# A change to a kernel

A Trainium2 kernel in Tile. Each change is traced through the code before it is run; then its result is given, and at the end why.

## The inputs

From the reference program:

~~~python
kernel_name = 'mk_sandwich_d1_jaxref_r8_e9f66d'
~~~

The reference program's inputs, by name, type and shape:

~~~text
L0_attn_x: float32 [1, 2048, 256]
L0_attn_wq_codes: float32 [256, 2048]
L0_attn_wq_scales: float32 [8, 2048]
L0_attn_bq: float32 [2048]
L0_attn_wk_codes: float32 [256, 2048]
L0_attn_wk_scales: float32 [8, 2048]
L0_attn_bk: float32 [2048]
L0_attn_wv_codes: float32 [256, 2048]
L0_attn_wv_scales: float32 [8, 2048]
L0_attn_bv: float32 [2048]
L0_attn_wo_codes: float32 [2048, 256]
L0_attn_wo_scales: float32 [64, 256]
L0_attn_bo: float32 [256]
L0_ffn_Wr: float32 [256, 8]
L0_ffn_Wg: float32 [8, 256, 176]
L0_ffn_Wu: float32 [8, 256, 176]
L0_ffn_Wd: float32 [8, 176, 256]
~~~

## The kernel

This version passes the check below. Parts that the changes do not touch are left out, as marked.

~~~python
from contextlib import ExitStack
import concourse.bass as bass
import concourse.tile as tile
from concourse import bass_isa, mybir
from concourse.masks import make_identity
from concourse._compat import with_exitstack
F32 = mybir.dt.float32
F32R = mybir.dt.float32r
BF = mybir.dt.bfloat16
HP = mybir.dt.float16
I32 = mybir.dt.int32
U32 = mybir.dt.uint32
AF = mybir.ActivationFunctionType
ALU = mybir.AluOpType
AX = mybir.AxisListType
PSUM = bass.MemoryType.PSUM
DRAM = bass.MemoryType.DRAM
S = 2048
D = 256
NH = 16
F = NH * 128
NT = S // 128
E = 8
I = 176
EI = E * I
NCH = EI // 128
EPS = 1e-5
ISQ = 1.0 / 128.0 ** 0.5
XS = 1024.0
PS = 16384.0
NX = 21
@with_exitstack
def sandwich(
    ctx: ExitStack,
# ... lines 35 to 49 left out
    wg: bass.AP,
    wu: bass.AP,
    wd: bass.AP,
    sel8: bass.AP,
    out: bass.AP,
):
    nc = tc.nc
    const = ctx.enter_context(tc.tile_pool(name="const", bufs=1))
    dram = ctx.enter_context(tc.tile_pool(name="dram", bufs=1, space=DRAM))
    ot_d = [dram.tile([128, 2, NH, 2, 256], HP, name=f"ot_d{b}") for b in range(4)]
    nhalf = const.tile([128, 4], F32)
    nc.gpsimd.memset(nhalf, -0.5)
    bT = const.tile([128, 3, NH], F32)
    bqs = const.tile([128, 2, NH], F32)
    sig = const.tile([128, 4, 3], F32)
    ssc = const.tile([128, 2], F32)
    sgv = const.tile([128, 1], F32)
    def rstd_of(mv, n, pool):
        v = pool.tile([128, n], F32, name="ln_v")
        nc.vector.tensor_scalar(v, mv[:, :, 1], EPS, None, ALU.add)
        r = pool.tile([128, n], F32, name="ln_r")
        nc.gpsimd.tensor_tensor(r, v, nhalf[:, :n], ALU.pow)
        return r
    manual = ctx.enter_context(tc.manual_schedule())
    ident = const.tile([128, 128], F32)
    iota8 = const.tile([128, 8], F32)
    one3 = const.tile([3, 128], F32)
    bvT = bT[:, 2]
    bv3 = const.tile([128, NH, 3], BF)
    rst = const.tile([128, 2, E], F32)
    rw = const.tile([128, 2, 2, E], F32R)
    res = const.tile([128, 2, NH], F32)
    def tail_consts(i):
        if i == 0:
            nc.sync.dma_start(out=rst, in_=wr.rearrange("(kc p) e -> p kc e", p=128))
            nc.gpsimd.iota(iota8, [[1, 8]], base=0, channel_multiplier=0,
                           allow_small_or_imprecise_dtypes=True)
        else:
            nc.gpsimd.tensor_copy(bv3[:, :, 0], bvT)
            nc.gpsimd.tensor_tensor(res[:, 0], bvT, bv3[:, :, 0], ALU.subtract)
            nc.gpsimd.tensor_copy(bv3[:, :, 1], res[:, 0])
            nc.gpsimd.tensor_tensor(res[:, 1], res[:, 0], bv3[:, :, 1], ALU.subtract)
            nc.gpsimd.tensor_copy(bv3[:, :, 2], res[:, 1])
            nc.gpsimd.tensor_copy(rw[:, 0], rst)
            nc.gpsimd.tensor_tensor(rw[:, 1], rst, rw[:, 0].bitcast(F32), ALU.subtract)
    small = ctx.enter_context(tc.tile_pool(name="small", bufs=4))
    proj_ctx = ExitStack()
    xpool = proj_ctx.enter_context(tc.tile_pool(name="xT", bufs=1, side="right"))
    xnT = xpool.tile([128, NT, 4, 128], HP)
    wpool = proj_ctx.enter_context(tc.tile_pool(name="w", bufs=2, side="right"))
    stage = proj_ctx.enter_context(tc.tile_pool(name="stage", bufs=1, side="right"))
    W = {}
    raw = {}
    def load_w(p, which, piece):
# ... lines 104 to 107 left out
        }[which]
        cols = bass.ts(p, 256)
        if piece == 0:
            raw[(p, which)] = (
                stage.tile([128, 2, 256], F32, name="st_s"),
                stage.tile([128, 2, 256], F32, name="st_c"),
            )
        sc, cd = raw[(p, which)]
        if piece < 4:
            sv = scales.rearrange("(kc b) n -> b kc n", b=4)
            nc.gpsimd.dma_start(
                out=sc[32 * piece : 32 * piece + 32],
                in_=sv[piece : piece + 1, :, cols].to_broadcast([32, 2, 256]),
            )
        else:
            kc = piece - 4
            nc.gpsimd.dma_start(out=cd[:, kc], in_=codes[bass.ts(kc, 128), cols])
    def weight_steps(h, t):
        if h % 2 == 1:
            v_at, p = 3, (h + 3) // 2
        else:
            v_at, p = None, h // 2 + 1
        if p >= NH // 2:
            return
        if h == 0:
# ... lines 133 to 137 left out
            done = {5: "v", 13: "k"}
        elif v_at is None:
            plan = {i: ("k", (i,)) for i in range(6)}
            plan.update({8 + i: ("q", (i,)) for i in range(6)})
            done = {7: "k", 15: "q"}
        else:
            plan = {v_at + i: ("v", (i,)) for i in range(6)}
            done = {v_at + 7: "v"}
        if h == 1 and t == 1:
            dequant(1, "q")
        if t in plan:
# ... lines 149 to 153 left out
    IX = {"q": 0, "k": 1, "v": 2}
    def scale_s(which):
        f = sig[:, 2, IX[which] : IX[which] + 1]
        ps, sc, cd = raw[(0, which)]
        nc.scalar.activation(sc, ps, AF.Copy, scale=f)
        raw[(0, which)] = (sc, cd)
    def dequant(p, which):
        sc, cd = raw.pop((p, which))
        f = sig[:, 2, IX[which] : IX[which] + 1]
        if p > 0:
            nc.gpsimd.tensor_scalar(sc, sc, f, 1.0, ALU.mult, ALU.mult)
        w = wpool.tile([128, 2, 256], BF, name="w" + which)
        nc.gpsimd.tensor_tensor(w, cd, sc, ALU.mult)
        W[(p, which)] = w
    psA = ctx.enter_context(tc.tile_pool(name="psA", bufs=1, space=PSUM))
    psS = ctx.enter_context(tc.tile_pool(name="psS", bufs=3, space=PSUM))
    def s_pair():
        return psS.tile([128, 2, 512], F32, name="s", tag="s", bufs=3)
    kqv = ctx.enter_context(tc.tile_pool(name="kqv", bufs=2))
    soft_ctx, pt_ctx = ExitStack(), ExitStack()
    K = {}
    Q = {}
    V = {}
    pending = []
    def flush():
        while pending:
            pending.pop(0)()
    def proj_psum(tag):
        if tag == "s":
            return s_pair()[:, 0]
        return psA.tile([128, 512], F32, name="pj", tag=tag)
    KP = {}
    def kq_tile(which, h, b):
        if which == "q":
            return kqv.tile([128, 2, 512], HP, name="qT", bufs=3)
        if b % 2 == 0:
            KP[h] = kqv.tile([128, 2, 2, 512], HP, name="kT", tag="x", bufs=NX)
        return KP[h][:, b % 2]
    def proj_qk(which, h, b, tag="pj", wide=None):
        w = W[(h // 2, which)]
        bias = bqs[:, IX[which], h : h + 1]
        ps = proj_psum(tag)
        col = bass.ts(h % 2, 128)
        n = 0
        for kc in range(2):
            for hl in range(2):
                nc.tensor.matmul(
                    ps, w[:, kc, col], xnT[:, 4 * b : 4 * b + 4, hl * 2 + kc, :],
                    start=(n == 0), stop=(n == 3),
                )
                n += 1
        t = kq_tile(which, h, b)
        if wide is None:
            nc.scalar.activation(t[:, 0, :], ps, AF.Identity, bias=bias)
            pending.append(lambda: nc.vector.scalar_tensor_tensor(
                t[:, 1, :], ps, bias, t[:, 0, :], ALU.add, ALU.subtract
            ))
        else:
            t32 = wide.tile([128, 512], F32, name="t32")
            nc.scalar.activation(t32, ps, AF.Identity, bias=bias)
            nc.gpsimd.tensor_copy(t[:, 0, :], t32)
            nc.gpsimd.tensor_tensor(t[:, 1, :], t32, t[:, 0, :], ALU.subtract)
        (Q if which == "q" else K)[(h, b)] = t
    def proj_v(p, t0, n, tag="pj", wide=None):
        w = W[(p, "v")]
        ps = proj_psum(tag)
        for j in range(n):
            i = 0
            for kc in range(2):
                for hl in range(2):
                    nc.tensor.matmul(
                        ps[:, bass.ts(j, 256)], xnT[:, t0 + j, hl * 2 + kc, :],
                        w[:, kc, :], start=(i == 0), stop=(i == 3),
                    )
                    i += 1
        if t0 % 4 == 0:
            V[(p, t0 // 4)] = kqv.tile([128, 2, 4, 256], HP, name="v", tag="x", bufs=NX)
        v = V[(p, t0 // 4)]
        sl = slice(t0 % 4, t0 % 4 + n)
        psv = ps[:, : n * 256].rearrange("p (t d) -> p t d", d=256)
        if wide is None:
            nc.scalar.copy(v[:, 0, sl, :], psv)
            pending.append(lambda: nc.vector.tensor_tensor(
                v[:, 1, sl, :], psv, v[:, 0, sl, :], ALU.subtract
            ))
        else:
            t32 = wide.tile([128, 512], F32, name="t32")[:, : n * 256].rearrange(
                "p (t d) -> p t d", d=256
            )
            nc.scalar.copy(t32, psv)
            nc.gpsimd.tensor_copy(v[:, 0, sl, :], t32)
            nc.gpsimd.tensor_tensor(v[:, 1, sl, :], t32, v[:, 0, sl, :], ALU.subtract)
# ... lines 246 to 249 left out
    with tc.tile_pool(name="start", bufs=4) as st:
        xv = x.rearrange("b (c p t) d -> p (b c) t d", p=128, t=4)
        xts = [st.tile([128, 4, D], F32, name="xt") for c in range(4)]
        s8 = st.tile([8, 2, 128], F32, bufs=1)
        smax = st.tile([128, 3, 128], F32, bufs=1)
        b48 = st.tile([48, 128], F32, bufs=1)
        sc8 = st.tile([8, 3, 256], F32, bufs=1)
# ... lines 257 to 270 left out
        ):
            nc.gpsimd.dma_start(out=sc8[:, i], in_=scales[:, 0:256])
            cd = st.tile([128, 2, 256], F32, name="cd0", bufs=3)
# ... lines 274 to 277 left out
        for q in range(4):
            hs = slice(4 * q, 4 * q + 4)
            wc = kqv.tile([128, 4, D], F32, name="woc", tag="x", bufs=NX)
            nc.sync.dma_start(out=wc, in_=co[:, hs])
            ws = kqv.tile([128, 4, D], F32, name="wos", tag="x", bufs=NX)
# ... lines 283 to 290 left out
        def scale_bcast(which, ps):
            i, cd = cds[which]
            for kc in range(2):
                nc.tensor.matmul(
                    ps[:, bass.ts(kc, 256)], s8[:, kc], sc8[:, i], start=True, stop=True
                )
            sc = st.tile([128, 2, 256], F32, name="sc0", bufs=3)
            raw[(0, which)] = (ps.rearrange("p (k n) -> p k n", k=2), sc, cd)
        sm = st.tile([128, 8], F32, bufs=1)
        t3 = st.tile([3, 6], F32, bufs=1)
        sgp = {}
        def sig_bias():
            ps = psA.tile([128, 512], F32, name="bps", tag="pj")
            nc.tensor.transpose(ps[:, :48], b48, ident[:48, :48])
            sgp["b"] = ps
        def sig_local():
            ps = sgp["b"][:, :48].rearrange("p (i h) -> p i h", i=3)
            nc.vector.tensor_reduce(
                sm[:, 3:5], ps[:, 0:2], AX.X, ALU.max, apply_absolute_value=True
            )
            nc.vector.scalar_tensor_tensor(
                sm[:, 0:2], sm[:, 3:5], 1.0 / XS, sm[:, 0:2], ALU.mult, ALU.max
            )
            nc.vector.tensor_copy(bT, ps)
        def sig_rows():
            ps = psA.tile([128, 512], F32, name="smt", tag="pj")
            nc.tensor.transpose(ps[:3, :128], sm[:, 0:3], ident)
            sgp["t"] = ps
        def sig_pow():
            nc.vector.tensor_reduce(t3[:, 0:1], sgp["t"][:3, :128], AX.X, ALU.max)
            nc.vector.tensor_scalar(t3[:, 1:2], t3[:, 0:1], 1e-30, None, ALU.max)
            nc.vector.tensor_scalar(
                t3.bitcast(I32)[:, 2:3], t3.bitcast(I32)[:, 1:2], 0x7F800000, None,
                ALU.bitwise_and,
            )
            nc.vector.tensor_scalar(t3[:, 3:6], ident[:3, :3], t3[:, 2:3], None, ALU.mult)
            ps = psA.tile([128, 512], F32, name="sgb", tag="pj")
            nc.tensor.matmul(ps[:, :3], one3, t3[:, 3:6], start=True, stop=True)
            sgp["s"] = ps
        def sig_all():
            nc.vector.tensor_scalar(sig[:, 0], sgp["s"][:, :3], 0.125, None, ALU.mult)
            nc.vector.reciprocal(sig[:, 1], sig[:, 0])
            nc.vector.tensor_scalar(sig[:, 2], sig[:, 1], 1.0 / XS, None, ALU.mult)
        def sig_rest():
            for i in range(2):
                nc.vector.tensor_scalar(
                    bqs[:, i], bT[:, i], sig[:, 1, i : i + 1], None, ALU.mult
                )
            nc.vector.scalar_tensor_tensor(
                ssc[:, 0:1], sig[:, 0, 0:1], ISQ, sig[:, 0, 1:2], ALU.mult, ALU.mult
            )
            nc.vector.tensor_scalar(ssc[:, 1:2], ssc[:, 0:1], -1.0, None, ALU.mult)
        mvs, rs, nbs, xns, xps = {}, {}, {}, {}, {}
        def ln0_stats(c, between=None):
            mvs[c] = st.tile([128, 4, 2], F32, name="mv")
            bs = st.tile([128, 4, 6], F32, name="bs")
# ... lines 347 to 352 left out
            v = st.tile([128, 4], F32, name="v0")
# ... lines 354 to 356 left out
            rs[c] = st.tile([128, 4], F32, name="r0")
            nc.gpsimd.tensor_tensor(rs[c], v, nhalf, ALU.pow)
        def ln0_nb(c):
            nbs[c] = st.tile([128, 4], F32, name="nb0")
            nc.vector.scalar_tensor_tensor(
                nbs[c], mvs[c][:, :, 0], -1.0, rs[c], ALU.mult, ALU.mult
            )
        def ln0_norm(c, eng):
            xns[c] = st.tile([128, 4, D], F32, name="xn", bufs=4)
            for t in range(4):
                r = rs[c][:, t : t + 1]
                if eng is nc.scalar:
# ... lines 369 to 371 left out
                    )
                else:
                    eng.tensor_scalar(
                        xns[c][:, t, :], xts[c][:, t, :], mvs[c][:, t, 0:1], r,
                        ALU.subtract, ALU.mult,
                    )
        def ln0_tr(c):
            xps[c] = s_pair()
            for t in range(4):
                for kc in range(2):
                    nc.tensor.transpose(
                        xps[c][:, kc, bass.ts(t, 128)], xns[c][:, t, bass.ts(kc, 128)], ident
                    )
        def xn_part(c, hl):
            return xnT[:, 4 * c : 4 * c + 4, 2 * hl : 2 * hl + 2, :].rearrange(
                "p t k q -> p k t q"
            )
        def ln0_high(c):
            nc.scalar.copy(
                xn_part(c, 0), xps[c].rearrange("p k (t q) -> p k t q", q=128)
            )
        def ln0_low(c):
            nc.vector.tensor_tensor(
                xn_part(c, 1), xps[c].rearrange("p k (t q) -> p k t q", q=128),
                xn_part(c, 0), ALU.subtract,
            )
# ... lines 398 to 412 left out
        scale_bcast("v", psA.tile([128, 512], F32, name="scv", tag="pv"))
# ... lines 414 to 435 left out
        dequant(0, "v")
        proj_qk("q", 0, 0, "pv")
        flush()
        ln0_low(3)
        proj_qk("k", 0, 1, "s")
        flush()
        proj_qk("k", 0, 2)
        proj_qk("k", 0, 3, "pv")
        flush()
    pt = pt_ctx.enter_context(tc.tile_pool(name="pt", bufs=2, reuse_waits="tile"))
    soft = soft_ctx.enter_context(tc.tile_pool(name="soft", bufs=2, reuse_waits="tile"))
    PT, PTL = {}, {}
    def scores_half(h, t, half, m):
        q = Q[(h, t // 4)]
        qc = bass.ts(t % 4, 128)
        s = s_pair()
        for j in range(2):
            k = K[(h, 2 * half + j)]
            nc.tensor.matmul(s[:, j, :], q[:, 0, qc], k[:, 0, :], start=True, stop=False)
            nc.tensor.matmul(s[:, j, :], q[:, 0, qc], k[:, 1, :], start=False, stop=False)
        for j in range(2):
            k = K[(h, 2 * half + j)]
            nc.tensor.matmul(s[:, j, :], q[:, 1, qc], k[:, 0, :], start=False, stop=True)
        nc.vector.tensor_reduce(m[:, half : half + 1], s, AX.XY, ALU.max)
        return s
    def negmax(m):
        nc.vector.tensor_scalar(
            m[:, 2:3], m[:, 0:1], m[:, 1:2], ssc[:, 1:2], ALU.max, ALU.mult
        )
    def softmax(pair, m):
        p = soft.tile([128, S], F32, name="p")
        for i, s in enumerate(pair):
            nc.scalar.activation(
                p[:, bass.ts(i, 1024)], s,
                AF.Exp, bias=m[:, 2:3], scale=ssc[:, 0:1], accum_out=m[:, 3 + i : 4 + i],
            )
        return p
    def recip(m):
        nc.vector.tensor_scalar(
            m[:, 5:6], m[:, 3:4], m[:, 4:5], 1.0 / PS, ALU.add, ALU.mult
        )
        nc.vector.reciprocal(m[:, 6:7], m[:, 5:6])
    def high_part(h, t, m, p):
        ph = kqv.tile([128, S], HP, name="ph", tag="x", bufs=NX)
        nc.scalar.activation(ph, p, AF.Copy, scale=m[:, 6:7])
        if t % 4 == 0:
            PT[(h, t // 4)] = pt.tile([128, 4, 16, 128], HP, name="pth")
        nc.sync.dma_start_transpose(
            out=PT[(h, t // 4)][:, t % 4], in_=ph
        )
        return ph
    LOW = {}
    def low_half(half, h, t, m, p, ph):
        if half == 0:
            LOW[(h, t)] = kqv.tile([128, S], HP, name="pl", tag="x", bufs=NX)
        pl = LOW[(h, t)]
        cs = bass.ts(half, 1024)
        nc.vector.scalar_tensor_tensor(
            pl[:, cs], p[:, cs], m[:, 6:7], ph[:, cs], ALU.mult, ALU.subtract
        )
        if half == 1:
            if t % 4 == 0:
                PTL[(h, t // 4)] = pt.tile([128, 4, 16, 128], HP, name="ptl")
            nc.sync.dma_start_transpose(
                out=PTL[(h, t // 4)][:, t % 4], in_=LOW.pop((h, t))
            )
    pvps = {}
    def halves(t):
        return t.rearrange("p (f q) -> p f q", f=2)
    PV_ORDER = [(c, i) for c in range(16) for i in (0, 1)]
    PV_ORDER += [(c, 2) for c in range(16)]
    def pv_part(h, b, e):
        if e == 0:
            pvps[(h, b)] = psA.tile([128, 512], F32, name="pv")
        ps = pvps[(h, b)]
        dc = bass.ts(h % 2, 128)
        for n in range(6 * e, 6 * e + 6):
            c, i = PV_ORDER[n]
            d = (PTL if i == 2 else PT)[(h, b)]
            nc.tensor.matmul(
                ps, V[(h // 2, c // 4)][:, i % 2, c % 4, dc], d[:, :, c, :],
                start=(n == 0), stop=(n == 47),
            )
        if e == 7:
            if (h, b) == (NH - 1, 3):
                o = kqv.tile([128, 2, 2, 256], HP, name="o_last", tag="x", bufs=NX)
                ps2 = halves(ps)
                nc.scalar.activation(o[:, :, 0, :], ps2, AF.Copy, scale=1.0 / PS)
                nc.vector.scalar_tensor_tensor(
                    o[:, :, 1, :], ps2, 1.0 / PS, o[:, :, 0, :], ALU.mult, ALU.subtract
                )
            else:
                o = soft.tile([128, 2, 2, 256], HP, name="o", bufs=1)
                t32 = soft.tile([128, 512], F32, name="t32")
                nc.scalar.activation(t32, ps, AF.Copy, scale=1.0 / PS)
                nc.gpsimd.tensor_copy(o[:, :, 0, :], halves(t32))
                nc.gpsimd.tensor_tensor(
                    o[:, :, 1, :], halves(t32), o[:, :, 0, :], ALU.subtract
                )
            nc.gpsimd.dma_start(
                out=ot_d[b][:, :, h].rearrange("p f l q -> p f (l q)"),
                in_=o.rearrange("p f l q -> p f (l q)"),
            )
    QK = {0: ("q", 0, 1), 2: ("k", 1, 0), 4: ("q", 0, 2), 6: ("k", 1, 1),
          8: ("q", 0, 3), 10: ("k", 1, 2), 12: ("q", 1, 0), 14: ("k", 1, 3)}
    LASTQ = {0: 1, 1: 2, 4: 3}
    def fill(h, t):
        p = h // 2
        if h == 0 and t < 6:
            proj_v(0, 4 + 2 * t, 2, "pv")
        if h == NH - 1:
            if t in LASTQ:
                proj_qk("q", h, LASTQ[t], wide=soft)
        elif t in QK:
            kind, dh, b = QK[t]
            if h + dh < NH:
                proj_qk(kind, h + dh, b, wide=soft)
        elif h % 2 == 0:
            if t in (3, 5) and h > 0:
                proj_v(p, 12 + (t - 3) // 2, 1, wide=soft)
            elif t == 7 and h > 0:
                proj_v(p, 14, 2, wide=soft)
            elif t >= 9 and p + 1 < NH // 2:
                proj_v(p + 1, (t - 9) // 2, 1, wide=soft)
        elif p + 1 < NH // 2:
            proj_v(p + 1, 4 + t // 2, 1, wide=soft)
    def pv_unit(u):
        n, e = divmod(u - PVLAG, 8)
        if 0 <= n < 4 * NH:
            pv_part(n // 4, n % 4, e)
    def dequant_wo(j):
        sc, cd = wo_raw[j // 2]
        if j % 4 == 0:
            wo.append(kqv.tile([128, 8, D], BF, name="wo", tag="x", bufs=NX))
        hs = slice(2 * (j % 4), 2 * (j % 4) + 2)
        rs = slice(2 * (j % 2), 2 * (j % 2) + 2)
        nc.gpsimd.tensor_tensor(wo[j // 4][:, hs], cd[:, rs], sc[:, rs], ALU.mult)
    def bias_row():
        pb = psA.tile([128, 512], F32, name="pb", tag="pj")
        for h in range(NH):
            nc.tensor.matmul(
                pb[:3, :D], bv3[:, h, :], wo[h // 8][:, h % 8, :],
                start=(h == 0), stop=(h == NH - 1),
            )
        b3 = small.tile([3, D], F32, name="b3", bufs=1)
        nc.scalar.copy(b3, pb[:3, :D])
        return b3
    def bias_row2(b3):
        pb2 = psA.tile([128, 512], F32, name="pb2", tag="pj")
        nc.tensor.matmul(pb2[:, :D], one3, b3, start=True, stop=True)
        nc.vector.tensor_copy(crow, pb2[:, :D])
    def split_piece(dst, stg, on_pool):
        nc.scalar.copy(dst[0], stg)
        eng = nc.gpsimd if on_pool else nc.vector
        eng.tensor_tensor(dst[1], stg, dst[0].bitcast(F32), ALU.subtract)
    gu_raw = {}
    def load_gu(src, i, pool, tag, bufs, eng=None):
        kc, eh = divmod(i, 2)
        stg = pool.tile([128, 4, I], F32, name="gu_raw", tag=tag, bufs=bufs)
        (eng or nc.sync).dma_start(
            out=stg,
            in_=src.rearrange("e (kc p) i -> kc p e i", p=128)[kc][:, 4 * eh : 4 * eh + 4],
        )
        return stg
    def split_gu(dst, i, stg, on_pool):
        kc, eh = divmod(i, 2)
        cs = slice(64 * eh, 64 * eh + 64)
        split_piece(
            (dst[:, 0, kc, :, cs], dst[:, 1, kc, :, cs]),
            stg.rearrange("p e i -> p (e i)").rearrange("p (r c) -> p c r", c=NCH), on_pool,
        )
    OIN = {}
    def load_oi(b, half, j, tag="x", eng=None):
        oi = kqv.tile(
            [128, 4, 2, 256], HP, name="oi", tag=tag, bufs=NX
        )
        (eng or nc.sync).dma_start(
            out=oi.rearrange("p h l q -> p (h l q)"),
            in_=ot_d[b][:, half, 4 * j : 4 * j + 4].rearrange("p h l q -> p (h l q)"),
        )
        OIN[(b, half, j)] = oi
    PVLAG = 13
    NS = NH * NT
    prev = None
    gw, crow, brow = None, None, None
    gst = {}
    AT, MV, XT, CT = {}, {}, {}, {}
    OPS = {}
    def aux_psum(shape, dtype, name, tag):
        if tag == "s":
            return psS.tile(shape, dtype, name=name + "_s", tag="s", bufs=3)
        return psA.tile(shape, dtype, name=name, tag=tag)
    def op_mm(b, half, js, tag="pj", part=3):
        if js[0] == 0:
            if half == 0:
                AT[b] = kqv.tile([128, 4, D], F32, name="at", tag="x", bufs=NX)
                MV[b] = small.tile([128, 4, 2], F32, name="mv")
        first = (0, 3) if part == 2 else (0,)
        last = (part, 3)
        if js[0] in first:
            OPS[(b, half)] = aux_psum([128, 2, D], F32, "op", tag)
        ps = OPS[(b, half)]
        for j in js:
            oi = OIN.pop((b, half, j))
            for t in range(2):
                for hh in range(4):
                    for hl in range(2):
                        nc.tensor.matmul(
                            ps[:, t], oi[:, hh, hl, bass.ts(t, 128)],
                            wo[j // 2][:, 4 * (j % 2) + hh, :],
                            start=(j in first and t == 0 and hh == 0 and hl == 0),
                            stop=(j in last and t == 1 and hh == 3 and hl == 1),
                        )
        at = AT[b]
        tt = slice(2 * half, 2 * half + 2)
        cb = crow.unsqueeze(1).to_broadcast([128, 2, D])
        if js[-1] == 3:
            add = at[:, tt] if part == 2 else cb
            nc.vector.scalar_tensor_tensor(
                at[:, tt], ps, sig[:, 0, 2:3], add, ALU.mult, ALU.add,
            )
            stats(at, MV[b], 2 * half, 2 * half + 2)
        elif js[-1] == part:
            nc.scalar.activation(at[:, tt], ps, AF.Copy, scale=sig[:, 0, 2:3])
            nc.gpsimd.tensor_tensor(at[:, tt], at[:, tt], cb, ALU.add)
    def op_pass(b, half, tag="pj"):
        op_mm(b, half, (0, 1, 2, 3), tag)
    def stats(src, mv, t0, t1):
        bs = small.tile([128, 4, 6], F32, name="bs")
        for t in range(t0, t1):
            nc.vector.bn_stats(bs[:, t], src[:, t, :])
        for t in range(t0, t1):
            nc.vector.bn_aggr(mv[:, t, :], bs[:, t])
    def norm(dst, src, mv, r):
        for t in range(4):
            nc.vector.tensor_scalar(
                dst[:, t, :], src[:, t, :], mv[:, t, 0:1], r[:, t : t + 1],
                ALU.subtract, ALU.mult,
            )
    R1, R2, MV2 = {}, {}, {}
    def ln_a(b):
        R1[b] = rstd_of(MV[b], 4, small)
    def ln_b1(b):
        norm(AT[b], AT[b], MV[b], R1[b])
        nc.vector.tensor_tensor(X1[b], AT[b], X1[b], ALU.add)
    def ln_b2(b):
        MV2[b] = small.tile([128, 4, 2], F32, name="mv2")
        stats(X1[b], MV2[b], 0, 4)
        R2[b] = rstd_of(MV2[b], 4, small)
    def ln_c(b):
        norm(AT[b], X1[b], MV2[b], R2[b])
    X1 = {}
    XV = x.rearrange("b (c p t) d -> p (b c) t d", p=128, t=4)
    GW_LOAD = {2: 0, 4: 1, 6: 2, 8: 3}
    GW_SPLIT = {5: 0, 7: 1, 9: 2, 11: 3}
    OI_LOAD = {
        3: (0, 1, 0), 5: (0, 1, 1), 7: (0, 1, 2), 9: (1, 0, 0), 10: (1, 0, 1),
        12: (0, 0, 3), 13: (0, 1, 3), 14: (1, 0, 2),
    }
    OI_USE = {
        5: (0, (0,)), 6: (0, (1,)), 7: (0, (2,)), 8: (1, (0,)), 9: (1, (1,)), 10: (1, (2,)),
        14: (0, (3,)), 15: (1, (3,)),
    }
    def early(t):
        nonlocal crow, brow
        if t == 7:
            crow = small.tile([128, D], F32, name="crow", bufs=1)
            brow = kqv.tile([128, D], F32, name="brow", tag="x", bufs=NX)
            nc.sync.dma_start(out=brow, in_=bo.partition_broadcast(128))
        if t == 9:
            gst["b3"] = bias_row()
        if t == 11:
            bias_row2(gst.pop("b3"))
        if t == 13:
            nc.gpsimd.tensor_tensor(crow, crow, brow, ALU.add)
        if t in (8, 10, 12):
            load_oi(0, 0, t // 2 - 4, eng=nc.scalar)
    def late(t):
        nonlocal gw
        if t == 5:
            proj_ctx.close()
            rp = ctx.enter_context(tc.tile_pool(name="gw", bufs=1, side="right"))
            gw = rp.tile([128, 2, 2, NCH, 128], F32R)
        if t in OI_USE:
            op_mm(0, *OI_USE[t], "pj", 2)
        if t in GW_SPLIT:
            split_gu(gw, GW_SPLIT[t], gst.pop(GW_SPLIT[t]), True)
        if t in GW_LOAD:
            i = GW_LOAD[t]
            gst[i] = load_gu(wg, i, kqv, "x", NX, nc.scalar)
        if t in OI_LOAD:
            load_oi(*OI_LOAD[t], eng=nc.scalar)
        if t == 11:
            X1[0] = kqv.tile([128, 4, D], F32, name="x1_0", tag="x", bufs=NX)
            nc.scalar.dma_start(out=X1[0], in_=XV[:, 0])
    defer = False
    prev2 = None
    for g in range(NS + 2):
        h, t = divmod(g, NT)
        live = g < NS
        if live:
            m = small.tile([128, 8], F32, name="m", bufs=6)
            s0 = scores_half(h, t, 0, m)
            if g == 0:
                proj_v(0, 0, 2)
                proj_v(0, 2, 2, "pv")
        if prev is not None:
            recip(prev[2])
        if prev2 is not None:
            low_half(1, *prev2)
        flush()
        if defer:
            pv_unit(2 * g - 1)
            defer = False
        pv_unit(2 * g)
        if prev is not None:
            prev = (*prev, high_part(*prev))
# ... lines 753 to 758 left out
        prev2 = prev
        first = live and (2 * g + 1 - PVLAG) % 8 == 0
        if not first:
            pv_unit(2 * g + 1)
        if live:
            fill(h, t)
        if first and h == NH - 1:
            defer = True
        elif first:
            pv_unit(2 * g + 1)
        if live:
            prev = (h, t, m, p)
        else:
            prev = None
        if live:
            weight_steps(h, t)
        if h == 0 and t in (8, 9):
            tail_consts(t - 8)
        if 7 <= g < 15:
            dequant_wo(g - 7)
        if h == NH - 2:
            early(t)
        if h == NH - 1:
            late(t)
        if g == NS:
            ln_a(0)
        if g == NS + 1:
            load_oi(1, 0, 3)
            ust = [load_gu(wu, 0, kqv, "x", NX)]
            ust += [load_gu(wu, i, kqv, "x", NX) for i in range(1, 4)]
            ln_b1(0)
    UEND = 2 * (NS + 2)
    def tr(b, kc, tag="pj"):
        xn = AT[b]
        if kc == 0 and b == 0:
            XT[b] = [
                kqv.tile([128, 2, 512], F32R, name="xT0", tag="x", bufs=NX)
                for _ in range(2)
            ]
        elif kc == 0:
            xt = tl.tile([128, 2, 2, 512], F32R, name="xT", bufs=2)
            XT[b] = [xt[:, 0], xt[:, 1]]
        xh, xl = XT[b]
        ps = aux_psum([128, 512], F32, "trp", tag)
        for t in range(4):
            nc.tensor.transpose(ps[:, bass.ts(t, 128)], xn[:, t, bass.ts(kc, 128)], ident)
        nc.scalar.copy(xh[:, kc], ps)
        nc.vector.tensor_tensor(xl[:, kc], ps, xh[:, kc].bitcast(F32), ALU.subtract)
    LGT, LG, CW = {}, {}, {}
    def router_a(b, tag="pj"):
        xT = XT[b]
        ps = aux_psum([8, 512], F32, "rp", tag)
        n = 0
        for kc in range(2):
            for a, w in ((0, 0), (1, 0), (0, 1)):
                nc.tensor.matmul(
                    ps, rw[:, w, kc, :], xT[a][:, kc, :], start=(n == 0), stop=(n == 5)
                )
                n += 1
        if b == 0:
            LGT[b] = kqv.tile([8, 512], F32, name="lgT0", tag="x", bufs=NX)
        else:
            LGT[b] = tl.tile([8, 512], F32, name="lgT", tag="sg", bufs=3)
        nc.scalar.copy(LGT[b], ps)
    def router_b(b, tag="pj"):
        ps = aux_psum([128, 4, 8], F32, "lgp", tag)
        for t in range(4):
            nc.tensor.transpose(ps[:, t], LGT[b][:, bass.ts(t, 128)], ident[:8, :8])
        lg = small.tile([128, 4, 8], F32, name="lg", bufs=1)
        nc.vector.tensor_copy(lg, ps)
        mx = small.tile([128, 4, 8], F32, name="mx", bufs=1)
        ix = small.tile([128, 4, 8], U32, name="ix", bufs=1)
        for t in range(4):
            nc.vector.max(mx[:, t, :], lg[:, t, :])
        for t in range(4):
            nc.vector.max_index(ix[:, t, :], mx[:, t, :], lg[:, t, :])
        d12 = small.tile([128, 4, 2], F32, name="d12", bufs=1)
        nc.vector.tensor_tensor(d12[:, :, 0], mx[:, :, 0], mx[:, :, 1], ALU.subtract)
        nc.vector.tensor_tensor(d12[:, :, 1], mx[:, :, 1], mx[:, :, 0], ALU.subtract)
        w12 = small.tile([128, 4, 2], F32, name="w12", bufs=1)
        nc.scalar.activation(w12, d12, AF.Sigmoid)
        ixf = small.tile([128, 4, 2], F32, name="ixf", bufs=1)
        nc.vector.tensor_copy(ixf, ix[:, :, 0:2])
        LG[b] = (ixf, w12)
    def router_c(b):
        ixf, w12 = LG.pop(b)
        cw = small.tile([128, 2, 4, 8], F32, name="cw", bufs=1)
        sh = [128, 2, 4, 8]
        io = iota8.unsqueeze(1).unsqueeze(1).to_broadcast(sh)
        nc.vector.tensor_tensor(
            cw, io, ixf.rearrange("p t j -> p j t").unsqueeze(3).to_broadcast(sh),
            ALU.is_equal,
        )
        nc.vector.tensor_tensor(
            cw, cw, w12.rearrange("p t j -> p j t").unsqueeze(3).to_broadcast(sh), ALU.mult
        )
        cx = tl.tile([128, 4, 8, 16], F32, name="cx", tag="sg", bufs=3)
        sx = [128, 4, 8, 16]
        nc.vector.tensor_tensor(
            cx, cw[:, 0].unsqueeze(3).to_broadcast(sx), cw[:, 1].unsqueeze(3).to_broadcast(sx),
            ALU.add,
        )
        CW[b] = cx
    CU = {}
    def router_d(b, tag="pj"):
        cx = CW.pop(b)
        pc = aux_psum([128, 512], F32, "pct", tag)
        for t in range(4):
            nc.tensor.transpose(
                pc[:, bass.ts(t, 128)], cx[:, t].rearrange("p e r -> p (e r)"), ident
            )
        CU[b] = tl.tile([128, 512], F32, name="cu", bufs=2)
        nc.scalar.copy(CU[b], pc)
    HS, DPS = {}, {}
    def gate_up(b, c):
        xT = XT[b]
        ps = psS.tile([128, 2, 512], F32, name="gup", tag="s", bufs=3)
        for i, w in enumerate((gw, uw)):
            n = 0
            for kc in range(2):
# ... lines 879 to 884 left out
        sg = tl.tile([128, 512], F32, name="sg", bufs=3)
        cu = CU[b]
        cg = tl.tile([128, 512], F32, name="cg", bufs=2)
        hh = tl.tile([128, 2, 512], F32R, name="hh", bufs=3)
        ends = b == 3 and c >= NCH - 2
        parts = 2 if b == 3 and c == NCH - 1 else 1
        def low(f):
            fs = bass.ts(f, 512 // parts)
            nc.scalar.copy(hh[:, 0, fs], sg[:, fs])
            (nc.vector if ends else nc.gpsimd).tensor_tensor(
                hh[:, 1, fs], sg[:, fs], hh[:, 0, fs].bitcast(F32), ALU.subtract
            )
        for f in range(parts):
            fs = bass.ts(f, 512 // parts)
            nc.scalar.activation(sg[:, fs], ps[:, 0, fs], AF.Sigmoid)
            nc.vector.tensor_tensor(sg[:, fs], sg[:, fs], ps[:, 0, fs], ALU.mult)
# ... lines 901 to 904 left out
        low(parts - 1)
        HS[(b, c)] = hh
    def down(b, c):
        hh = HS.pop((b, c))
        if c == 0:
            two = psS.tile([128, 4, D], F32, name="dps", tag="s", bufs=3)
            one = psA.tile([128, 2, D], F32, name="dpa", tag="pj") if b == 3 else two
            DPS[b] = (one, two)
        for t in range(4):
            dps = DPS[b][t // 2]
            tc_ = bass.ts(t, 128)
            for i, (a, w) in enumerate(((0, 0), (0, 1), (1, 0))):
                nc.tensor.matmul(
                    dps[:, t, :], hh[:, a, tc_], dw[:, w, c],
                    start=(c == 0 and t % 2 == 0 and i == 0),
                    stop=(c == NCH - 1 and t % 2 == 1 and i == 2),
                )
    YT = {}
    def fin0(b):
        y = kqv.tile([128, 4, D], F32, name="y", tag="x", bufs=NX)
        nc.scalar.copy(y, DPS.pop(b)[1])
        YT[b] = y
    MV3, R3 = {}, {}
    def fin1(b):
        MV3[b] = small.tile([128, 4, 2], F32, name="mv3")
        stats(YT[b], MV3[b], 0, 4)
        R3[b] = rstd_of(MV3[b], 4, small)
    def fin2(b):
        y = YT[b]
        norm(y, y, MV3[b], R3[b])
        nc.vector.tensor_tensor(y, y, X1[b], ALU.add)
        nc.sync.dma_start(
            out=OV[:, b], in_=y
        )
    def loads(b, n=8):
        for i in range(n):
            load_oi(b, i // 4, i % 4)
    def fin_last(b):
        y = kqv.tile([128, 4, D], F32, name="y", tag="x", bufs=NX)
        mv = small.tile([128, 4, 2], F32, name="mv3")
        r = []
        for half, dps in enumerate(DPS[b]):
            t0 = 2 * half
            stats(dps, mv, t0, t0 + 2)
            r.append(rstd_of(mv[:, t0 : t0 + 2], 2, small))
        nb = small.tile([128, 2], F32, name="nb", bufs=1)
        for t in range(2):
# ... lines 952 to 958 left out
        for t in range(2):
# ... lines 960 to 962 left out
            )
        for half in range(2):
            ts_ = slice(2 * half, 2 * half + 2)
            nc.vector.tensor_tensor(y[:, ts_], y[:, ts_], X1[b][:, ts_], ALU.add)
            nc.sync.dma_start(out=OV[:, b, ts_], in_=y[:, ts_])
    OV = out.rearrange("b (c p t) d -> p (b c) t d", p=128, t=4)
    dsrc = wd.rearrange("e i d -> (e i) d").rearrange("(p c) d -> p c d", c=NCH)
    def load_d(c0):
        stg = kqv.tile([128, 4, D], F32, name="draw", tag="x", bufs=NX)
        c1 = min(c0 + 4, NCH)
        nc.sync.dma_start(out=stg[:, : c1 - c0], in_=dsrc[:, c0:c1])
        return stg, c0, c1
    def split_d(stg, c0, c1):
        split_piece((dw[:, 0, c0:c1], dw[:, 1, c0:c1]), stg[:, : c1 - c0], True)
    def load_x1(b):
        if b == 1:
            X1[b] = kqv.tile([128, 4, D], F32, name="x1_1", tag="x", bufs=NX)
        else:
            X1[b] = kqv.tile([128, 4, D], F32, name=f"x1_{b}", tag="x", bufs=NX)
        nc.sync.dma_start(out=X1[b], in_=XV[:, b])
    pv_unit(UEND)
    soft_ctx.close()
    nc.scalar.activation(sgv, ssc[:, 0:1], AF.Sigmoid)
    uwp = ctx.enter_context(tc.tile_pool(name="uw", bufs=1, side="right", reuse_waits="tile"))
    uw = uwp.tile([128, 2, 2, NCH, 128], F32R)
    d0 = load_d(0)
    d1 = load_d(4)
    op_mm(1, 0, (0, 1, 2), "s")
    ln_b2(0)
    split_gu(uw, 0, ust[0], True)
    ln_c(0)
    for e in range(1, 5):
        pv_unit(UEND + e)
    tr(0, 0, "s")
    tr(0, 1, "s")
    split_gu(uw, 1, ust[1], False)
    op_mm(1, 0, (3,), "s")
    for j in range(4):
        load_oi(1, 1, j)
    router_a(0, "s")
    for e in range(5, 7):
        pv_unit(UEND + e)
    split_gu(uw, 2, ust[2], True)
    router_b(0, "s")
    split_gu(uw, 3, ust[3], False)
    for e in range(7, 9):
        pv_unit(UEND + e)
    pt_ctx.close()
    tl = ctx.enter_context(tc.tile_pool(name="tl", bufs=1, reuse_waits="tile"))
    dw = tl.tile([128, 2, NCH, D], F32R)
    router_c(0)
    split_d(*d0)
    load_x1(1)
    op_mm(1, 1, (0, 1), "s")
    router_d(0, "s")
    split_d(*d1)
    op_mm(1, 1, (2, 3), "s")
    ln_a(1)
    d2 = load_d(8)
    PREP = {
        0: [ln_c],
        1: [lambda b: tr(b, 0)],
        2: [lambda b: tr(b, 1)],
# ... lines 1026 to 1030 left out
    PREP2 = {
        5: [lambda b: op_pass(b, 0)],
        7: [lambda b: op_pass(b, 1)],
        8: [ln_a],
        9: [ln_b1],
        10: [ln_b2],
    }
    FIRST = {
        0: [lambda: ln_b1(1)],
        1: [lambda: ln_b2(1)],
        2: [lambda: ln_c(1), lambda: split_d(*d2), lambda: load_x1(2)],
        3: [lambda: op_pass(2, 0, "pv")],
        5: [lambda: tr(1, 0), lambda: op_pass(2, 1, "pv"), lambda: loads(3, 7)],
        6: [lambda: tr(1, 1)],
        7: [lambda: router_a(1)],
        8: [lambda: router_b(1), lambda: router_c(1), lambda: ln_a(2)],
        9: [lambda: router_d(1), lambda: ln_b1(2)],
        10: [lambda: ln_b2(2)],
    }
    FIN = {2: fin1, 3: fin2}
    loads(2)
    for q in range(4 * NCH + 2):
        b, c = divmod(q, NCH)
        if b < 4:
            gate_up(b, c)
        if q >= 2:
            pb, pc_ = divmod(q - 2, NCH)
            down(pb, pc_)
            if pc_ == NCH - 1 and pb < 3:
                fin0(pb)
        if b == 0:
            for f in FIRST.get(c, []):
                f()
        elif b < 3:
            for f in PREP.get(c, []):
                f(b + 1)
        if b == 1:
            for f in PREP2.get(c, []):
                f(b + 2)
        if 0 < b < 4 and c in FIN:
            FIN[c](b - 1)
        if (b, c) == (1, 3):
            load_oi(3, 1, 3)
            load_x1(3)
    fin_last(3)
_INS = [
# ... lines 1077 to 1082 left out
def kernel(**inputs):
    import numpy as np
    import concourse.bacc as bacc
    from concourse.bass_utils import run_bass_kernel_spmd
    nc = bacc.Bacc("TRN2", target_bir_lowering=False, num_devices=1)
    arrays, args = {}, []
    def add(name, a):
        a = np.ascontiguousarray(a)
        arrays[name] = a
        args.append(
            nc.dram_tensor(name, a.shape, mybir.dt.from_np(a.dtype), kind="ExternalInput").ap()
        )
# ... lines 1095 to 1101 left out
    args.append(nc.dram_tensor("out_0", (1, S, D), F32, kind="ExternalOutput").ap())
# ... lines 1103 to 1107 left out
~~~

## The check

Each version is built for the chip and then run in the instruction-level simulator with its race detector on. The run must end, and the outputs must be finite and agree with the reference within bounds. A version can fail by a data race, a semaphore race, a deadlock, NaN or inf, wrong values, a read of memory that it has not written, or a refusal by the build. The simulator fills memory that was never written with NaN and refuses most reads of bytes that still belong to an earlier tile. Tile gives a tile its slot at its first write; tiles of one tag take their slots in the order in which the code first writes them, while other ready work may be reordered; a deadlock over slots is found when the kernel is built. The race detector takes semaphore waits and drains, with what follows from them, as order. Queue order serves between TensorE's matmuls and transposes, except in the row-tile case below; on another engine it does not order a compute instruction's write after an earlier compute instruction's read, whatever the distance. It also counts as data races, when nothing orders them, two engines on one PSUM bank and 32-partition quadrant, reads included; two matmuls from different row tiles of one tiling mode into one bank and quadrant; and two Pool instructions in which different Q7 cores both read or both write the same 16 partitions, the cores being counted from each operand's start partition. A wait on an engine's compute instruction covers its earlier compute instructions. Most reads of SBUF or PSUM bytes last written under another tensor's name are refused, padding included.

## Change 1, to the kernel above

~~~diff
--- before.py
+++ after.py
@@ -28,7 +28,7 @@
 ISQ = 1.0 / 128.0 ** 0.5
 XS = 1024.0
 PS = 16384.0
-NX = 21
+NX = 22
 @with_exitstack
 def sandwich(
     ctx: ExitStack,
@@ -56,7 +56,7 @@
     nc = tc.nc
     const = ctx.enter_context(tc.tile_pool(name="const", bufs=1))
     dram = ctx.enter_context(tc.tile_pool(name="dram", bufs=1, space=DRAM))
-    ot_d = [dram.tile([128, 2, NH, 2, 256], HP, name=f"ot_d{b}") for b in range(4)]
+    ot_d = [dram.tile([128, 2, NH - 1, 2, 256], HP, name=f"ot_d{b}") for b in range(4)]
     nhalf = const.tile([128, 4], F32)
     nc.gpsimd.memset(nhalf, -0.5)
     bT = const.tile([128, 3, NH], F32)
@@ -442,7 +442,7 @@
         proj_qk("k", 0, 2)
         proj_qk("k", 0, 3, "pv")
         flush()
-    pt = pt_ctx.enter_context(tc.tile_pool(name="pt", bufs=2, reuse_waits="tile"))
+    pt = pt_ctx.enter_context(tc.tile_pool(name="pt", bufs=3, reuse_waits="tile"))
     soft = soft_ctx.enter_context(tc.tile_pool(name="soft", bufs=2, reuse_waits="tile"))
     PT, PTL = {}, {}
     def scores_half(h, t, half, m):
@@ -478,10 +478,10 @@
     def high_part(h, t, m, p):
         ph = kqv.tile([128, S], HP, name="ph", tag="x", bufs=NX)
         nc.scalar.activation(ph, p, AF.Copy, scale=m[:, 6:7])
-        if t % 4 == 0:
-            PT[(h, t // 4)] = pt.tile([128, 4, 16, 128], HP, name="pth")
+        if t % 2 == 0:
+            PT[(h, t // 2)] = pt.tile([128, 2, 16, 128], HP, name="pth")
         nc.sync.dma_start_transpose(
-            out=PT[(h, t // 4)][:, t % 4], in_=ph
+            out=PT[(h, t // 2)][:, t % 2], in_=ph
         )
         return ph
     LOW = {}
@@ -494,12 +494,13 @@
             pl[:, cs], p[:, cs], m[:, 6:7], ph[:, cs], ALU.mult, ALU.subtract
         )
         if half == 1:
-            if t % 4 == 0:
-                PTL[(h, t // 4)] = pt.tile([128, 4, 16, 128], HP, name="ptl")
+            if t % 2 == 0:
+                PTL[(h, t // 2)] = pt.tile([128, 2, 16, 128], HP, name="ptl")
             nc.sync.dma_start_transpose(
-                out=PTL[(h, t // 4)][:, t % 4], in_=LOW.pop((h, t))
+                out=PTL[(h, t // 2)][:, t % 2], in_=LOW.pop((h, t))
             )
     pvps = {}
+    O15 = {}
     def halves(t):
         return t.rearrange("p (f q) -> p f q", f=2)
     PV_ORDER = [(c, i) for c in range(16) for i in (0, 1)]
@@ -509,40 +510,45 @@
             pvps[(h, b)] = psA.tile([128, 512], F32, name="pv")
         ps = pvps[(h, b)]
         dc = bass.ts(h % 2, 128)
-        for n in range(6 * e, 6 * e + 6):
+        f = e // 4
+        for n in range(12 * (e % 4), 12 * (e % 4) + 12):
             c, i = PV_ORDER[n]
-            d = (PTL if i == 2 else PT)[(h, b)]
+            d = (PTL if i == 2 else PT)[(h, 2 * b + f)]
             nc.tensor.matmul(
-                ps, V[(h // 2, c // 4)][:, i % 2, c % 4, dc], d[:, :, c, :],
-                start=(n == 0), stop=(n == 47),
+                ps[:, bass.ts(f, 256)], V[(h // 2, c // 4)][:, i % 2, c % 4, dc],
+                d[:, :, c, :], start=(n == 0), stop=(n == 47),
             )
         if e == 7:
+            if h == NH - 1:
+                o = kqv.tile([128, 2, 2, 256], HP, name="o_last", tag="x", bufs=NX)
+                O15[b] = o
+            else:
+                o = soft.tile([128, 2, 2, 256], HP, name="o", bufs=1)
             if (h, b) == (NH - 1, 3):
-                o = kqv.tile([128, 2, 2, 256], HP, name="o_last", tag="x", bufs=NX)
                 ps2 = halves(ps)
                 nc.scalar.activation(o[:, :, 0, :], ps2, AF.Copy, scale=1.0 / PS)
                 nc.vector.scalar_tensor_tensor(
                     o[:, :, 1, :], ps2, 1.0 / PS, o[:, :, 0, :], ALU.mult, ALU.subtract
                 )
             else:
-                o = soft.tile([128, 2, 2, 256], HP, name="o", bufs=1)
                 t32 = soft.tile([128, 512], F32, name="t32")
                 nc.scalar.activation(t32, ps, AF.Copy, scale=1.0 / PS)
                 nc.gpsimd.tensor_copy(o[:, :, 0, :], halves(t32))
                 nc.gpsimd.tensor_tensor(
                     o[:, :, 1, :], halves(t32), o[:, :, 0, :], ALU.subtract
                 )
-            nc.gpsimd.dma_start(
-                out=ot_d[b][:, :, h].rearrange("p f l q -> p f (l q)"),
-                in_=o.rearrange("p f l q -> p f (l q)"),
-            )
+            if h < NH - 1:
+                nc.gpsimd.dma_start(
+                    out=ot_d[b][:, :, h].rearrange("p f l q -> p f (l q)"),
+                    in_=o.rearrange("p f l q -> p f (l q)"),
+                )
     QK = {0: ("q", 0, 1), 2: ("k", 1, 0), 4: ("q", 0, 2), 6: ("k", 1, 1),
           8: ("q", 0, 3), 10: ("k", 1, 2), 12: ("q", 1, 0), 14: ("k", 1, 3)}
     LASTQ = {0: 1, 1: 2, 4: 3}
     def fill(h, t):
         p = h // 2
-        if h == 0 and t < 6:
-            proj_v(0, 4 + 2 * t, 2, "pv")
+        if h == 0 and t < 5:
+            proj_v(0, 6 + 2 * t, 2, "pv", wide=soft)
         if h == NH - 1:
             if t in LASTQ:
                 proj_qk("q", h, LASTQ[t], wide=soft)
@@ -551,14 +557,17 @@
             if h + dh < NH:
                 proj_qk(kind, h + dh, b, wide=soft)
         elif h % 2 == 0:
-            if t in (3, 5) and h > 0:
-                proj_v(p, 12 + (t - 3) // 2, 1, wide=soft)
-            elif t == 7 and h > 0:
-                proj_v(p, 14, 2, wide=soft)
-            elif t >= 9 and p + 1 < NH // 2:
-                proj_v(p + 1, (t - 9) // 2, 1, wide=soft)
+            if t == 1 and h > 0:
+                proj_v(p, 14, 1, wide=soft)
+            elif t == 3 and h > 0:
+                proj_v(p, 15, 1, wide=soft)
+            elif t >= 5 and p + 1 < NH // 2:
+                if h > 0 or t > 7:
+                    proj_v(p + 1, (t - 5) // 2, 1, wide=soft)
+                elif t == 7:
+                    proj_v(p + 1, 0, 2, wide=soft)
         elif p + 1 < NH // 2:
-            proj_v(p + 1, 4 + t // 2, 1, wide=soft)
+            proj_v(p + 1, 6 + t // 2, 1, wide=soft)
     def pv_unit(u):
         n, e = divmod(u - PVLAG, 8)
         if 0 <= n < 4 * NH:
@@ -606,15 +615,14 @@
         )
     OIN = {}
     def load_oi(b, half, j, tag="x", eng=None):
-        oi = kqv.tile(
-            [128, 4, 2, 256], HP, name="oi", tag=tag, bufs=NX
-        )
+        n = 4 if j < 3 else 3
+        oi = kqv.tile([128, n, 2, 256], HP, name="oi", tag=tag, bufs=NX)
         (eng or nc.sync).dma_start(
             out=oi.rearrange("p h l q -> p (h l q)"),
-            in_=ot_d[b][:, half, 4 * j : 4 * j + 4].rearrange("p h l q -> p (h l q)"),
-        )
-        OIN[(b, half, j)] = oi
-    PVLAG = 13
+            in_=ot_d[b][:, half, 4 * j : 4 * j + n].rearrange("p h l q -> p (h l q)"),
+        )
+        OIN[(b, half, j)] = [oi[:, hh] for hh in range(n)]
+    PVLAG = 9
     NS = NH * NT
     prev = None
     gw, crow, brow = None, None, None
@@ -637,11 +645,13 @@
         ps = OPS[(b, half)]
         for j in js:
             oi = OIN.pop((b, half, j))
+            if j == 3:
+                oi.append(O15[b][:, half])
             for t in range(2):
                 for hh in range(4):
                     for hl in range(2):
                         nc.tensor.matmul(
-                            ps[:, t], oi[:, hh, hl, bass.ts(t, 128)],
+                            ps[:, t], oi[hh][:, hl, bass.ts(t, 128)],
                             wo[j // 2][:, 4 * (j % 2) + hh, :],
                             start=(j in first and t == 0 and hh == 0 and hl == 0),
                             stop=(j in last and t == 1 and hh == 3 and hl == 1),
@@ -686,15 +696,16 @@
         norm(AT[b], X1[b], MV2[b], R2[b])
     X1 = {}
     XV = x.rearrange("b (c p t) d -> p (b c) t d", p=128, t=4)
-    GW_LOAD = {2: 0, 4: 1, 6: 2, 8: 3}
+    GW_LOAD = {1: 0, 3: 1, 5: 2, 7: 3}
     GW_SPLIT = {5: 0, 7: 1, 9: 2, 11: 3}
     OI_LOAD = {
-        3: (0, 1, 0), 5: (0, 1, 1), 7: (0, 1, 2), 9: (1, 0, 0), 10: (1, 0, 1),
-        12: (0, 0, 3), 13: (0, 1, 3), 14: (1, 0, 2),
+        2: (0, 1, 0), 4: (0, 1, 1), 6: (0, 1, 2), 8: (0, 0, 3), 9: (0, 1, 3),
+        10: (1, 0, 0), 11: (1, 0, 1), 12: (1, 0, 2), 13: (1, 0, 3),
     }
     OI_USE = {
-        5: (0, (0,)), 6: (0, (1,)), 7: (0, (2,)), 8: (1, (0,)), 9: (1, (1,)), 10: (1, (2,)),
-        14: (0, (3,)), 15: (1, (3,)),
+        3: (0, 0, (0,)), 5: (0, 0, (1,)), 6: (0, 0, (2,)), 7: (0, 1, (0,)), 8: (0, 1, (1,)),
+        9: (0, 1, (2,)), 10: (0, 0, (3,)), 11: (0, 1, (3,)),
+        12: (1, 0, (0,)), 13: (1, 0, (1,)), 14: (1, 0, (2,)), 15: (1, 0, (3,)),
     }
     def early(t):
         nonlocal crow, brow
@@ -717,7 +728,8 @@
             rp = ctx.enter_context(tc.tile_pool(name="gw", bufs=1, side="right"))
             gw = rp.tile([128, 2, 2, NCH, 128], F32R)
         if t in OI_USE:
-            op_mm(0, *OI_USE[t], "pj", 2)
+            b = OI_USE[t][0]
+            op_mm(*OI_USE[t], "pj", 2 if b == 0 else 3)
         if t in GW_SPLIT:
             split_gu(gw, GW_SPLIT[t], gst.pop(GW_SPLIT[t]), True)
         if t in GW_LOAD:
@@ -725,9 +737,12 @@
             gst[i] = load_gu(wg, i, kqv, "x", NX, nc.scalar)
         if t in OI_LOAD:
             load_oi(*OI_LOAD[t], eng=nc.scalar)
-        if t == 11:
+        if t == 0:
             X1[0] = kqv.tile([128, 4, D], F32, name="x1_0", tag="x", bufs=NX)
             nc.scalar.dma_start(out=X1[0], in_=XV[:, 0])
+        LN0 = {12: ln_a, 13: ln_b1, 14: ln_b2, 15: ln_c}
+        if t in LN0:
+            LN0[t](0)
     defer = False
     prev2 = None
     for g in range(NS + 2):
@@ -739,6 +754,7 @@
             if g == 0:
                 proj_v(0, 0, 2)
                 proj_v(0, 2, 2, "pv")
+                proj_v(0, 4, 2, "s", wide=soft)
         if prev is not None:
             recip(prev[2])
         if prev2 is not None:
@@ -781,12 +797,9 @@
         if h == NH - 1:
             late(t)
         if g == NS:
-            ln_a(0)
-        if g == NS + 1:
-            load_oi(1, 0, 3)
-            ust = [load_gu(wu, 0, kqv, "x", NX)]
-            ust += [load_gu(wu, i, kqv, "x", NX) for i in range(1, 4)]
-            ln_b1(0)
+            ust = [load_gu(wu, i, kqv, "x", NX) for i in range(4)]
+            for j in range(4):
+                load_oi(1, 1, j)
     UEND = 2 * (NS + 2)
     def tr(b, kc, tag="pj"):
         xn = AT[b]
@@ -987,26 +1000,19 @@
     uw = uwp.tile([128, 2, 2, NCH, 128], F32R)
     d0 = load_d(0)
     d1 = load_d(4)
-    op_mm(1, 0, (0, 1, 2), "s")
-    ln_b2(0)
+    loads(2)
     split_gu(uw, 0, ust[0], True)
-    ln_c(0)
-    for e in range(1, 5):
-        pv_unit(UEND + e)
     tr(0, 0, "s")
+    pv_unit(UEND + 1)
+    split_gu(uw, 1, ust[1], False)
     tr(0, 1, "s")
-    split_gu(uw, 1, ust[1], False)
-    op_mm(1, 0, (3,), "s")
-    for j in range(4):
-        load_oi(1, 1, j)
+    pv_unit(UEND + 2)
+    split_gu(uw, 2, ust[2], True)
     router_a(0, "s")
-    for e in range(5, 7):
-        pv_unit(UEND + e)
-    split_gu(uw, 2, ust[2], True)
+    pv_unit(UEND + 3)
+    split_gu(uw, 3, ust[3], False)
     router_b(0, "s")
-    split_gu(uw, 3, ust[3], False)
-    for e in range(7, 9):
-        pv_unit(UEND + e)
+    pv_unit(UEND + 4)
     pt_ctx.close()
     tl = ctx.enter_context(tc.tile_pool(name="tl", bufs=1, reuse_waits="tile"))
     dw = tl.tile([128, 2, NCH, D], F32R)
@@ -1048,7 +1054,6 @@
         10: [lambda: ln_b2(2)],
     }
     FIN = {2: fin1, 3: fin2}
-    loads(2)
     for q in range(4 * NCH + 2):
         b, c = divmod(q, NCH)
         if b < 4:
~~~

### Trace

1. The diff, hunk by hunk.
- `NX` 21→22: tag "x" of `kqv` gains one 4096 B slot.
- `ot_d` holds 15 heads; head 15 stays on chip.
- `pt`: bufs 3, tiles of two query tiles instead of four.
- `high_part` / `low_half`: keys `t // 2`.
- `pv_part`: two 256-column groups in bank "pv"; `O15[b]` keeps head 15 in tag "x".
- `fill` and g == 0: V projections earlier, one through tag "s".
- `load_oi`: three heads for j = 3, and a list in `OIN`.
- `PVLAG` 9.
- `op_mm`: appends `O15[b][:, half]`.
- `GW_LOAD`, `OI_LOAD`, `OI_USE`, `late`: new timetable; block 1 half 0 and LN of block 0 move into head 15.
- g == NS: `ust` and the four `load_oi(1, 1, j)`.
- Tail: `loads(2)` moves to before the first `split_gu`, and the order changes.

2. Space. `pt` was 2 tags × 2 × 16384 = 65536 B and is now 2 × 3 × 8192 = 49152 B. `soft` is 16384 + 2048 + 4096 = 22528 B. The right side in the main loop is `xnT` 16384 + w 6144 + stage 4096 = 26624 B. The old main peak over the base is 65536 + 22528 + 26624 = 114688 B. `tl` is `dw` 22528 + xT 16384 + sg 6144 + cu 4096 + cg 4096 + hh 12288 = 65536 B; with `gw` and `uw` (22528 each) that makes 110592 B. The new tail adds 4096 for `NX`, giving 114688 B, exactly the old peak. The new main loop is 4096 + 98304 = 102400 B. Space closes.

3. Are the transposed probabilities there when read? Block n has e = 0 at u = 8n+9, so g = 4n+4, second unit. By then `high_part` of tile 4n+3 and `low_half(1)` of tile 4n+2 are written in the code. The f = 0 group reads tiles 4n and 4n+1. The f = 1 group starts at u = 8n+13, g = 4n+6, after `low_half(1)` of tile 4n+3 at g = 4n+5. Half 2n is last read at g = 4n+6 and the tile three later is first written at g = 4n+7. Half 2n+1 is last read at u = 8n+16 (g = 4n+8), its successor being written at g = 4n+9. Three slots suffice. Tile adds the waits on the transposing DMAs.

4. Accumulation bits. `start=(n == 0)` for f = 1 clears the bits of the whole bank, as the Trainium skill states under PSUM. It clears bits and not data, and the f = 0 group has already had its n = 47, so its sum stays. `o` reads the bank only at e = 7.

5. V tiles. Head 0 writes t0 = 0, 2, 4 at g = 0, then 6, 8, 10, 12, 14 at t = 0..4. `V[(0, 1)]` is made at t0 = 4, before 6 fills its second part. Unit 9 at g = 4 comes after `fill` because `first` holds, so tag "pv" is not taken twice. For pair 1: 0 and 1 at t = 7, then 2, 3, 4, 5; head 1 gives 6..13; head 2 gives 14 at t = 1 and 15 at t = 3. Block (2, 0) starts at g = 36, t = 4. `done = {5: "v", ...}` precedes t = 7, though the lines that act on it in `weight_steps` are left out.

6. Last units. Block 63 has u = 513..520. The loop ends at 515, `pv_unit(UEND)` is 516, and the four calls after it are 517..520. All eight parts are present. `O15[0]` comes at u = 496, t = 8, and is read at t = 10 and 11. `O15[1]` comes at t = 12 and is read at t = 15. `ot_d` for head 14, block 0 is stored at g = 232 and read at head 15, t = 8. These close.

7. Tag "pj" has one slot. Who holds it in head 15? The new `OI_USE` has `3: (0, 0, (0,))`, then 5 and 6. At t = 3 `op_mm` runs `OPS[(b, half)] = aux_psum([128, 2, D], F32, "op", tag)` with tag "pj". That tile gets further matmuls at t = 5 and 6, and its reader `nc.scalar.activation(at[:, tt], ps, ...)` comes only at t = 6, since `js[-1] == part` needs j = 2. So the slot is held from t = 3 to t = 6.

8. Does anything else first write "pj" at t = 4? `LASTQ = {0: 1, 1: 2, 4: 3}` is unchanged, and `fill(15, 4)` calls `proj_qk("q", h, LASTQ[t], wide=soft)` with the default `tag="pj"`. Its first matmul needs the one slot. The release depends on the `op` matmuls at t = 5 and 6, which follow it on TensorE. Under `tc.manual_schedule()`, taken as keeping the written order, TensorE waits for work queued behind itself. Before the change, `OI_USE` began at t = 5, after the last query projection. If ready work were moved ahead, the matmuls of t = 5 and 6 could go first, so this cycle rests on the order being kept.

9. Other "pj" holds. (0, 1) takes t = 7..9, the j = 3 parts take t = 10 and 11 singly, and (1, 0) takes t = 12..15. No projection falls there. Only t = 4 collides.

10. Tag "x" in head 15. At t = 0 the live tiles are wo 2, K 2, V 4, oi 3, ph/pl 2 and `X1[0]`, 14 in all. At t = 4 there are 17, at t = 8 again 17, at t = 13 15. That is within 22.

11. Tag "x" at the moved `loads(2)`. Live with later uses: wo 2, V of pair 7 4 (last read by unit 520), `X1[0]`, `AT[0]`, `AT[1]`, `ust` 4, oi(1, 1, ·) 4, `O15[1]`, `O15[2]`, d0 and d1: 21. `loads(2)` wants eight more, and one slot is free. After it in the code only `split_gu(uw, 0, ust[0], True)` frees one before `tr(0, 0, "s")`, whose `nc.scalar.copy(xh[:, kc], ps)` first writes another "x" tile. Tiles of one tag are first written in order, so `xT0` waits for all eight loads. The `split_gu(uw, 1, ...)` copy that would free the next slot is queued on ScalarE behind that copy. Two slots against eight needed: a second cycle.

12. The old order at this place: before `d0` the live tiles were wo 2, V 4, X1, AT, oi 4 and ust 4, 16 in all, then 18 with d0 and d1. The later oi loads came after tiles had been freed. So the old order fits in its slots and the new one does not.

13. Weighing. Data paths, indices, accumulation and space hold. Two slot cycles remain: "pj" at head 15, t = 4, and "x" at `loads(2)`, with 29 tiles wanted for 22 slots. The first is met first; the second backs it independently. The forecast is a deadlock over slots, found at the build. The doubt is how far the scheduler may move ready work around them.

Verdict before the run: it deadlocks (chance of passing: 8 in 100).

### Result

The version deadlocked.

~~~text
DeadlockException: Deadlock detected!
Tile pj_16775 (needed by I-16776, InstMatmult from kernel.py::200) is waiting for a slot of tag 'pj' (without tag= or offset=, a tile's tag is its name) of pool 'psA' (bufs=1); all of that tag's slots are held by op_16707.
If the tiles on a line above must be live at the same time, raise bufs= for their tag or give some of them another tag.
  line 1108, in kernel: with tile.TileContext(nc) as tc:
~~~

## Trying a fix

Steps 7 and 8 found it: `pj_16775` is the tile of the last query projection, and `op_16707` is the `OPS` tile holding the one slot of `pj`. Step 11's slip at `loads(2)` needs mending too. The projection fits at t = 3, before `late`.

~~~diff
--- before.py
+++ after.py
@@ -545,5 +545,5 @@
     QK = {0: ("q", 0, 1), 2: ("k", 1, 0), 4: ("q", 0, 2), 6: ("k", 1, 1),
           8: ("q", 0, 3), 10: ("k", 1, 2), 12: ("q", 1, 0), 14: ("k", 1, 3)}
-    LASTQ = {0: 1, 1: 2, 4: 3}
+    LASTQ = {0: 1, 1: 2, 3: 3}
     def fill(h, t):
         p = h // 2
@@ -1001,5 +1001,4 @@
     d0 = load_d(0)
     d1 = load_d(4)
-    loads(2)
     split_gu(uw, 0, ust[0], True)
     tr(0, 0, "s")
@@ -1055,4 +1054,5 @@
     }
     FIN = {2: fin1, 3: fin2}
+    loads(2)
     for q in range(4 * NCH + 2):
         b, c = divmod(q, NCH)
~~~

At t = 3 `scores_half` has finished with `Q[(15, 0)]`, so the three `qT` slots suffice, and `fill` precedes `op_mm`, so `pj` is free. Tag "x" peaks at 22 of 22 when `tr(0, 0, "s")` writes both `xT0` tiles; before the moved `loads(2)` 10 are live, giving 18 after it. That exact fit and the left-out lines are the remaining risk, since a fault behind the first could still show. A pass is more likely than not. Chance of passing: 77 in 100.

The patched version passed the check.

The run confirms that the patched version builds and passes; it was not run on a chip. The patch cures the cycle on "pj" by moving the last query projection one trip earlier, before the `op` tile. It gives up one part of the change, the early `loads(2)`, which is back just before the main loop. No run tested either hunk alone, so the fault at `loads(2)` stays a count from the code.

## Why change 1 failed

The deciding rule comes from the message: a tile waits while all slots of its tag are held. The wait is a cycle when the work that would free the slot stands behind the waiting instruction in the order kept under `tc.manual_schedule()`.

Before the change, `OI_USE` began at t = 5, after the last query projection at t = 4, so no projection fell inside an `op` accumulation in head 15.

On a chip. The build stops while the instructions are being ordered, so no program exists and nothing reaches a chip.

The trace in hindsight. The forecast was right. Steps 7 and 8 decided it, and they hold.

Step 5 leaned on `weight_steps`, partly left out. Step 8 assumed that `tc.manual_schedule()` keeps the written order; the message bears that out for "pj".

Step 10's counts hold: after the loads of the trip, t = 4 has 17 live tiles of tag "x" and t = 13 has 15, within 22.

The second fault, in steps 11 and 12, recounts with one slip. The transposes of `tr(0, 1, "s")` run on TensorE and do not wait for the blocked copy, so they may free `AT[0]` as well. That makes at most three slots against eight, still too few. No run showed this fault: the first build stopped on "pj", and the patched version changed both places at once.

To carry over. When an accumulation kept open across loop trips is moved in a manually ordered kernel, list every first write to its single-slot PSUM tag between its first matmul and its last reader, default `tag=` arguments included.
